# A change to a kernel

A Trainium2 kernel in Tile. Each change is traced through the code before it is run; then its result is given, and at the end why.

## The inputs

From the reference program:

~~~python
kernel_name = 'mk_seq_preln_d1_jaxref_r4_3aadac'
_drawn_inputs = setup_inputs
def setup_inputs(seed: int=0):
    np.random.seed(seed)
    _w = jnp.asarray
    def _L0_attn_setup():
        import jax, jax.numpy as jnp
        import numpy as np
        B, S, D = (4, 256, 512)
        H, G = (16, 2)
        HD = D // H
        def rotate_half(x):
            x1, x2 = (x[..., :x.shape[-1] // 2], x[..., x.shape[-1] // 2:])
            return jnp.concatenate([-x2, x1], axis=-1)
        key = jax.random.key(seed)
        ks = jax.random.split(key, 9)
        scale = 0.02
        return {'x': jax.random.normal(ks[0], (B, S, D), jnp.float32), 'wq': jax.random.normal(ks[1], (D, D), jnp.float32) * scale, 'bq': jnp.zeros((D,), jnp.float32), 'wk': jax.random.normal(ks[2], (D, G * HD), jnp.float32) * scale, 'bk': jnp.zeros((G * HD,), jnp.float32), 'wv': jax.random.normal(ks[3], (D, G * HD), jnp.float32) * scale, 'bv': jnp.zeros((G * HD,), jnp.float32), 'wo': jax.random.normal(ks[4], (D, D), jnp.float32) * scale, 'bo': jnp.zeros((D,), jnp.float32)}
    _L0_attn_in = _L0_attn_setup()
    def _L0_ffn_setup():
        import jax, jax.numpy as jnp
        import numpy as np
        E4M3_MAX = 448.0
        def _quant_e4m3(t):
            amax = jnp.max(jnp.abs(t)).astype(jnp.float32)
            scale = jnp.maximum(amax / E4M3_MAX, 1e-12)
            fp8 = (t.astype(jnp.float32) / scale).astype(jnp.float8_e4m3fn)
            return (fp8, scale)
        def _scaled_mm(a_fp8, b_fp8, sa, sb):
            acc = jnp.matmul(a_fp8.astype(jnp.float32), b_fp8.astype(jnp.float32))
            return (acc * (sa * sb)).astype(jnp.bfloat16)
        key = jax.random.key(seed)
        k1, k2 = jax.random.split(key)
        x = jax.random.normal(k1, (4, 512, 512), dtype=jnp.bfloat16)
        weight = (jax.random.normal(k2, (512, 512), dtype=jnp.bfloat16) * 0.02).astype(jnp.bfloat16)
        return {'x': x, 'weight': weight}
    _L0_ffn_in = _L0_ffn_setup()
    _d = {'L0_attn_x': _L0_attn_in['x'], 'L0_attn_wq': _L0_attn_in['wq'], 'L0_attn_bq': _L0_attn_in['bq'], 'L0_attn_wk': _L0_attn_in['wk'], 'L0_attn_bk': _L0_attn_in['bk'], 'L0_attn_wv': _L0_attn_in['wv'], 'L0_attn_bv': _L0_attn_in['bv'], 'L0_attn_wo': _L0_attn_in['wo'], 'L0_attn_bo': _L0_attn_in['bo'], 'L0_ffn_weight': _L0_ffn_in['weight']}
    _x0 = _d['L0_attn_x']
    _d['L0_attn_x'] = jax.random.normal(jax.random.fold_in(jax.random.key(seed), 1), (2, 2048, 512), dtype=_x0.dtype)
    del _x0
    return _d
def setup_inputs(seed=0):
    import zlib
    import numpy as np
    out = dict(_drawn_inputs(seed))
    spreads = {'L0_attn_bq': (0.0, 0.8),
     'L0_attn_bk': (0.0, 0.8),
     'L0_attn_bv': (0.0, 0.1),
     'L0_attn_bo': (0.0, 0.1)}
    factors = {'L0_attn_wq': 8.0, 'L0_attn_wk': 8.0, 'L0_attn_wv': 8.0}
    for name, (base, spread) in spreads.items():
        noise = np.random.default_rng([zlib.crc32(name.encode()), seed]).standard_normal(out[name].shape)
        drawn = base * np.exp(spread * noise) if base else spread * noise
        out[name] = jnp.asarray(drawn.astype(out[name].dtype))
    for name, factor in factors.items():
        out[name] = (out[name] * factor).astype(out[name].dtype)
    return out
~~~

## The kernel

This version passes the check below.

~~~python
from contextlib import ExitStack
import concourse.bass as bass
import concourse.tile as tile
from concourse import bass_isa, mybir
from concourse._compat import with_exitstack
from concourse.masks import make_identity
F32 = mybir.dt.float32
F32R = mybir.dt.float32r
BF16 = mybir.dt.bfloat16
U32 = mybir.dt.uint32
AF = mybir.ActivationFunctionType
ALU = mybir.AluOpType
AX = mybir.AxisListType
P = 128
HEADS = 16
GROUPS = 2
HD = 32
TB = 512
NT = TB // P
EPS = 1e-5
E4M3_MAX = 448.0
@with_exitstack
def preln_attn_fp8_ffn_kernel(
    ctx: ExitStack,
    tc: tile.TileContext,
    x: bass.AP,
    wq: bass.AP,
    bq: bass.AP,
    wk: bass.AP,
    bk: bass.AP,
    wv: bass.AP,
    bv: bass.AP,
    wo: bass.AP,
    bo: bass.AP,
    w_ffn: bass.AP,
    cos_t: bass.AP,
    sin_t: bass.AP,
    rot_t: bass.AP,
    out: bass.AP,
):
    nc = tc.nc
    B, S, D = x.shape
    NB = S // TB
    NTS = S // P
    NKB = S // TB
    DC = D // P
    NBLK = B * NB
    QUADS = HEADS // 4
    KD = GROUPS * HD
    SCALE = 1.0 / HD
    HB = 256
    HT = HB // P
    HALVES = TB // HB
    ROUND = 4
    ROUNDS = NTS // ROUND
    LEAD = 4
    ON_PE, ON_DVE, OTHER = "PE", "DVE", "other"
    LATER = "later"
    BACK = HB
    const = ctx.enter_context(tc.tile_pool(name="const", bufs=1))
    xpool = ctx.enter_context(tc.tile_pool(name="x", bufs=3))
    keys = ctx.enter_context(tc.tile_pool(name="keys", bufs=1))
    wide = ctx.enter_context(tc.tile_pool(name="wide", bufs=1))
    ppool = ctx.enter_context(tc.tile_pool(name="p", bufs=4))
    papool = ctx.enter_context(tc.tile_pool(name="pa", bufs=4))
    w2 = ctx.enter_context(tc.tile_pool(name="w2", bufs=6))
    cs = ctx.enter_context(tc.tile_pool(name="cs", bufs=1))
    small = ctx.enter_context(tc.tile_pool(name="small", bufs=4))
    dram = ctx.enter_context(tc.tile_pool(name="dram", bufs=1, space=bass.MemoryType.DRAM))
    ps_t = ctx.enter_context(tc.tile_pool(name="ps_t", bufs=1, space=bass.MemoryType.PSUM))
    ps_s = ctx.enter_context(tc.tile_pool(name="ps_s", bufs=1, space=bass.MemoryType.PSUM))
    ps_av = ctx.enter_context(tc.tile_pool(name="ps_av", bufs=1, space=bass.MemoryType.PSUM))
    def t2(name, dtype=F32):
        return w2.tile([P, TB], dtype, tag="w2", name=name)
    spread = [0]
    S_BANKS = 3
    s_next = [0]
    lent = [S_BANKS - 1]
    def s_bank():
        if s_next[0] == lent[0]:
            s_next[0] = (s_next[0] + 1) % S_BANKS
        tag = f"s{s_next[0]}"
        s_next[0] = (s_next[0] + 1) % S_BANKS
        return tag
    def bank(name, dtype=F32):
        shape = [P, TB * 4 // mybir.dt.size(dtype)] if dtype != F32 else [P, TB]
        if attending[0]:
            if lent[0] is None:
                lent[0] = s_next[0]
            return ps_s.tile(shape, dtype, tag=f"s{lent[0]}", name=name)
        if name[:2] in ("pk", "pq"):
            pool, tag = (ps_av, "av") if name[1] == "k" else (ps_s, f"s{S_BANKS - 1}")
            return pool.tile(shape, dtype, tag=tag, name=name)
        spread[0] += 1
        return ps_t.tile(shape, dtype, tag="EO"[spread[0] % 2], name=name)
    def give_back():
        if attending[0] and lent[0] is not None:
            s_next[0] = (lent[0] + 1) % S_BANKS
            lent[0] = None
    x_in = x.rearrange("b (n t p) d -> (b n) p t d", t=NT, p=P)
    y_out = out.rearrange("b (n t p) d -> (b n) p t d", t=NT, p=P)
    def load_x(n, name):
        t = xpool.tile([P, NT, D], F32, tag="x", name=f"x_{name}_{n}")
        nc.sync.dma_start(t, x_in[n])
        return t
    x_kv = {0: load_x(0, "kv")}
    wkv_sb = const.tile([P, DC, 2 * KD], F32, tag="wkv", name="wkv_sb")
    nc.scalar.dma_start(wkv_sb[:, :, :KD], wk.rearrange("(c p) n -> p c n", p=P))
    nc.scalar.dma_start(wkv_sb[:, :, KD:], wv.rearrange("(c p) n -> p c n", p=P))
    bkv_sb = const.tile([2 * KD, 1], F32, tag="bkv", name="bkv_sb")
    bq_sb = const.tile([P, DC], F32, tag="bq", name="bq_sb")
    with nc.allow_non_contiguous_dma(reason="biases onto partitions"):
        nc.scalar.dma_start(bkv_sb[:KD], bk.rearrange("(p o) -> p o", o=1))
        nc.scalar.dma_start(bkv_sb[KD:], bv.rearrange("(p o) -> p o", o=1))
    rot_sb = const.tile([P, P], F32, tag="rot", name="rot_sb")
    nc.scalar.dma_start(rot_sb, rot_t)
    attending = [False]
    def load_tables(n):
        blk = n % NB
        if attending[0] or n == 0:
            csb = cs.tile([P, 2, TB], F32, tag="cs", name=f"cs_{n}")
        else:
            csb = papool.tile([P, 2, TB], F32, tag="pa", name=f"cs_{n}")
        nc.sync.dma_start(csb[:, 0, :], cos_t[:, blk * TB : (blk + 1) * TB])
        nc.sync.dma_start(csb[:, 1, :], sin_t[:, blk * TB : (blk + 1) * TB])
        return csb
    tables = {0: load_tables(0)}
    x_kv[1] = load_x(1, "kv")
    wq_sb = const.tile([P, DC, D], F32, tag="wq", name="wq_sb")
    nc.scalar.dma_start(wq_sb, wq.rearrange("(c p) n -> p c n", p=P))
    with nc.allow_non_contiguous_dma(reason="biases onto partitions"):
        nc.scalar.dma_start(bq_sb, bq.rearrange("(c p) -> p c", p=P))
    tables[1] = load_tables(1)
    x_kv[2] = load_x(2, "kv")
    wo_sb = const.tile([P, DC, D], F32, tag="wo", name="wo_sb")
    ident = const.tile([P, P], F32, tag="ident", name="ident")
    make_identity(nc, ident)
    ident_bf = const.tile([P, P], BF16, tag="ident_bf", name="ident_bf")
    nc.vector.tensor_copy(ident_bf, ident)
    neg_half = const.tile([P, NT], F32, tag="neg_half", name="neg_half")
    nc.gpsimd.memset(neg_half, -0.5)
    ones = const.tile([P, HD], F32, tag="ones", name="ones")
    nc.gpsimd.memset(ones, 1.0)
    sel = const.tile([P, 4, P], F32R, tag="sel", name="sel")
    nc.gpsimd.memset(sel.bitcast(F32), 0.0)
    for j in range(4):
        nc.gpsimd.memset(sel[j * HD : j * HD + 2, j, :].bitcast(F32), -1.0)
    mrow = const.tile([P, HB], F32R, tag="mrow", name="mrow")
    nc.gpsimd.memset(mrow.bitcast(F32), 0.0)
    def layernorm_stats(src, mean, rstd, name, tiles=range(NT)):
        stats = small.tile([P, NT, 6], F32, tag="stats", name=f"stats_{name}")
        mv = small.tile([P, NT, 2], F32, tag="mv", name=f"mv_{name}")
        for i in tiles:
            yield ON_DVE
            nc.vector.bn_stats(stats[:, i, :], src[:, i, :])
            nc.vector.bn_aggr(mv[:, i, :], stats[:, i, :])
        at = slice(tiles[0], tiles[-1] + 1)
        var = small.tile([P, NT], F32, tag="var", name=f"var_{name}")
        engine = nc.gpsimd if attending[0] else nc.vector
        engine.tensor_scalar(var[:, at], mv[:, at, 1], EPS, None, ALU.add)
        engine.tensor_copy(mean[:, at], mv[:, at, 0])
        nc.gpsimd.tensor_tensor(rstd[:, at], var[:, at], neg_half[:, at], ALU.pow)
        if attending[0]:
            yield LATER
            yield OTHER
            yield LATER
    def quantized_scale(amax, scale, inv, name):
        across = bank(f"across_{name}")
        nc.tensor.transpose(across[:1, :P], amax, ident)
        whole = small.tile([1, 1], F32, tag="whole", name=f"whole_{name}")
        nc.vector.tensor_reduce(whole, across[:1, :P], AX.X, ALU.max)
        give_back()
        down = bank(f"down_{name}")
        nc.tensor.matmul(down[:, :1], sel[:1, 0, :].bitcast(F32), whole, start=True, stop=True)
        nc.vector.tensor_scalar(scale, down[:, :1], -1.0 / E4M3_MAX, 1e-12, ALU.mult, ALU.max)
        give_back()
        nc.vector.reciprocal(inv, scale)
    def round_e4m3(dst, v, magic):
        nc.vector.tensor_scalar(
            magic.bitcast(U32), v.bitcast(U32), 0x7F800000, None, ALU.bitwise_and
        )
        nc.vector.tensor_scalar(magic, magic, 2.0**-6, 1.5 * 2.0**20, ALU.max, ALU.mult)
        yield ON_DVE
        nc.vector.tensor_tensor(v, v, magic, ALU.add)
        nc.vector.tensor_tensor(dst, v, magic, ALU.subtract)
    def halves(src, rows, name):
        hi = t2(f"hi_{name}", F32R)
        lo = t2(f"lo_{name}", F32R)
        nc.scalar.copy(hi[:rows], src)
        nc.gpsimd.tensor_tensor(lo[:rows], src, hi[:rows].bitcast(F32), ALU.subtract)
        return hi, lo
    mean1 = const.tile([P, NBLK, NT], F32, tag="mean1", name="mean1")
    rstd1 = const.tile([P, NBLK, NT], F32, tag="rstd1", name="rstd1")
    def normalized(n, xt, xnT, name):
        def normalize(i):
            if attending[0]:
                xn = t2(f"xn_{name}_{i}")
                nc.scalar.activation(
                    xn, xt[:, i, :], AF.Identity, bias=neg_mean[:, i : i + 1]
                )
                nc.scalar.activation(xn, xn, AF.Copy, scale=rstd1[:, n, i : i + 1])
                return xn
            else:
                xn = ppool.tile([P, 2, TB], F32, tag="p", name=f"xn_{name}_{i}")[:, 0, :]
            nc.vector.tensor_scalar(
                xn,
                xt[:, i, :],
                mean1[:, n, i : i + 1],
                rstd1[:, n, i : i + 1],
                ALU.subtract,
                ALU.mult,
            )
            return xn
        if attending[0]:
            neg_mean = small.tile([P, NT], F32, tag="neg_mean", name=f"neg_mean_{name}")
            nc.scalar.mul(neg_mean, mean1[:, n, :], -1.0)
        for i in range(0, NT, 2):
            xn = {}
            for h in (i, i + 1):
                yield OTHER if attending[0] else ON_DVE
                xn[h] = normalize(h)
            for h in (i, i + 1):
                yield ON_PE
                tp = bank(f"tp_{name}_{h}")
                for c in range(DC):
                    nc.tensor.transpose(
                        tp[:, c * P : (c + 1) * P], xn[h][:, c * P : (c + 1) * P], ident
                    )
                nc.scalar.copy(
                    xnT[:, :, h * P : (h + 1) * P], tp.rearrange("p (c t) -> p c t", c=DC)
                )
                give_back()
    def product(dst, lhs, rhs, chunks=DC):
        for c in range(chunks):
            yield ON_PE
            nc.tensor.matmul(dst, lhs(c), rhs(c), start=(c == 0), stop=(c == chunks - 1))
    sign = const.tile([P, 1], F32, tag="sign", name="sign")
    nc.vector.tensor_reduce(sign, rot_sb, AX.X, ALU.add)
    nc.vector.tensor_scalar(sign, sign, -1.0, None, ALU.mult)
    def swapped(q, rows, name):
        t = t2(f"sw_{name}")
        half = HD // 2
        for at in range(0, rows, half):
            to = at ^ half
            nc.sync.dma_start(t[to : to + half, :], q[at : at + half, :])
        return t
    def rotate(t, csb, rows):
        nc.vector.scalar_tensor_tensor(
            t[:rows], t[:rows], sign[:rows], csb[:rows, 1, :], ALU.mult, ALU.mult
        )
    def rotated(q, csb, name):
        yield ON_PE
        r = bank(f"r_{name}")
        nc.tensor.matmul(r, rot_sb, q, start=True, stop=True)
        yield ON_DVE
        u = t2(f"u_{name}")
        nc.vector.tensor_tensor(u, r, csb[:, 1, :], ALU.mult)
        return u
    def rope(dst, q, u, rows, csb):
        nc.gpsimd.tensor_tensor(q[:rows], q[:rows], csb[:rows, 0, :], ALU.mult)
        nc.gpsimd.tensor_tensor(dst, u[:rows], q[:rows], ALU.add)
    stacked = {
        what: keys.tile([P, GROUPS, S], F32R, tag=what, name=what) for what in ("kS", "dkS")
    }
    halves_far = {
        (what, b): dram.tile([KD, 2, S], F32, tag=f"{what}_far_{b}", name=f"{what}_far_{b}")
        for what in ("kS", "dkS")
        for b in range(B)
    }
    vX = {}
    kx = const.tile([KD, BACK + TB], F32, tag="kx", name="kx")
    def stack(dst, src):
        for r, part in enumerate(src):
            nc.sync.dma_start(dst(slice(r * HD, (r + 1) * HD)).bitcast(F32), part)
    def fetch_keys(what, b, g):
        far = halves_far[what, b]
        stack(
            lambda rows: stacked[what][rows, g, :],
            [far[g * HD : (g + 1) * HD, h, :] for h in (0, 0, 1, 1)],
        )
    xnT_far = {
        n: dram.tile([P, DC, TB], F32, tag=f"xnT_far_{n}", name=f"xnT_far_{n}")
        for n in range(1, NBLK)
    }
    def load_xnT(n):
        t = xpool.tile([P, DC, TB], F32, tag="x", name=f"xnT_q_{n}")
        nc.sync.dma_start(t, xnT_far[n])
        return t
    def project_kv(n, xt, xnT, csb):
        b, blk = divmod(n, NB)
        yield from layernorm_stats(xt, mean1[:, n, :], rstd1[:, n, :], f"1_{n}")
        yield from normalized(n, xt, xnT, f"kv_{n}")
        if n > 0:
            nc.sync.dma_start(xnT_far[n], xnT)
        if b not in vX:
            vX[b] = wide.tile([P, NTS, GROUPS, HD], F32, tag="vX", name=f"vX_{b}", bufs=2)
        pk = bank(f"pk_{n}")
        yield from product(pk, lambda c: wkv_sb[:, c, :], lambda c: xnT[:, c, :])
        if blk == 0:
            nc.gpsimd.memset(kx[:, :BACK], 0.0)
        else:
            nc.gpsimd.tensor_copy(kx[:, :BACK], kx[:, TB:])
        kv = t2(f"kv_{n}")
        nc.scalar.activation(kv, pk, AF.Identity, bias=bkv_sb)
        give_back()
        if attending[0]:
            u = swapped(kv, KD, f"k_{n}")
        else:
            u = yield from rotated(kv, csb, f"k_{n}")
        yield ON_PE
        tv = bank(f"tv_{n}")
        for i in range(NT):
            nc.tensor.transpose(tv[:, i * P : (i + 1) * P], kv[:, i * P : (i + 1) * P], ident)
        nc.scalar.copy(
            vX[b][:, blk * NT : (blk + 1) * NT, :, :].rearrange("p i g d -> p i (g d)"),
            tv.rearrange("p (i k) -> p i k", i=NT)[:, :, KD:],
        )
        give_back()
        if attending[0]:
            beside.insert(0, Job(stack_keys(n, kv, u, csb), due=step[0] + 2))
        else:
            yield from stack_keys(n, kv, u, csb)
    def stack_keys(n, kv, u, csb):
        b, blk = divmod(n, NB)
        if attending[0]:
            yield ON_DVE
            rotate(u, csb, KD)
        rope(kx[:, BACK:], kv, u, KD, csb)
        if attending[0]:
            table_users[0] -= 1
        cols = slice(blk * TB, (blk + 1) * TB)
        for what in ("kS", "dkS"):
            yield OTHER
            if what == "kS":
                src = kx[:, BACK:]
            else:
                src = t2(f"dk_{n}")[:KD]
                nc.gpsimd.tensor_tensor(src, kx[:, BACK:], kx[:, :TB], ALU.subtract)
            if attending[0]:
                yield LATER
                yield OTHER
            far = halves_far[what, b]
            for h, part in enumerate(halves(src, KD, f"{what}_{n}")):
                nc.sync.dma_start(far[:, h, cols], part[:KD].bitcast(F32))
            if b == 0:
                far = far.rearrange("(g d) h t -> d h g t", g=GROUPS)
                stack(
                    lambda rows: stacked[what][rows, :, cols],
                    [far[:, h, :, cols] for h in (0, 0, 1, 1)],
                )
        keys_done.add(n)
    keys_done = set()
    table_users = [0]
    q_raw = {}
    def project_q(n, xnT, csb):
        for m in range(QUADS):
            pq = bank(f"pq_{n}_{m}")
            yield from product(
                pq, lambda c, m=m: wq_sb[:, c, m * P : (m + 1) * P], lambda c: xnT[:, c, :]
            )
            raw = wide.tile([P, TB], F32, tag="q", name=f"q_{n}_{m}", bufs=QUADS + 1)
            nc.scalar.activation(raw, pq, AF.Identity, bias=bq_sb[:, m : m + 1])
            give_back()
            if attending[0]:
                u = swapped(raw, P, f"q_{n}_{m}")
                beside.insert(0, Job(turn(n, m, raw, u, csb), due=step[0] + 2))
            else:
                u = yield from rotated(raw, csb, f"q_{n}_{m}")
                rope(raw, raw, u, P, csb)
                q_raw[n, m] = raw
                table_users[0] -= attending[0]
    def turn(n, m, raw, u, csb):
        yield ON_DVE
        rotate(u, csb, P)
        rope(raw, raw, u, P, csb)
        table_users[0] -= 1
        q_raw[n, m] = raw
    quads = [(n, quad) for n in range(NBLK) for quad in range(QUADS)]
    units = [(k, half) for k in range(len(quads)) for half in range(HALVES)]
    qst = {}
    landing = []
    def stack_queries(k):
        n, quad = quads[k]
        hi, lo = halves(q_raw.pop((n, quad)), P, f"q_{n}_{quad}")
        qst[k] = wide.tile([P, 4, TB], F32R, tag="qst", name=f"qst_{k}", bufs=2)
        far = dram.tile([P, 2, TB], F32, tag=f"q_far_{k % 2}", name=f"q_far_{k}")
        for h, part in enumerate((hi, lo)):
            nc.sync.dma_start(far[:, h, :], part.bitcast(F32))
        far = far.rearrange("(j d) h t -> d h j t", j=4)
        read = lambda: stack(
            lambda rows: qst[k][rows, :, :], [far[:, h, :, :] for h in (0, 1, 0, 1)]
        )
        if attending[0]:
            landing.append(read)
        else:
            read()
    def batch(k):
        return quads[k][0] // NB
    def group(k):
        return quads[k][1] // (QUADS // GROUPS)
    split = []
    def split_maxima():
        if split:
            mview, mx = split.pop()
            nc.gpsimd.tensor_tensor(
                mview[:, :, :, 1], mx, mview[:, :, :, 0].bitcast(F32), ALU.subtract
            )
    def scores_for_maxima():
        for u, (k, half) in enumerate(units):
            part = small.tile([P, HT, 4, NKB], F32, tag="part", name=f"part_{u}", bufs=3)
            order = [(i, kb) for i in range(HT) for kb in range(NKB)]
            for i, kb in order if u else sorted(order, key=lambda at: at[1]):
                for j in range(4):
                    s = ps_s.tile([P, TB], F32, tag=s_bank(), name=f"s_{u}_{i}_{kb}_{j}")
                    at = (half * HT + i) * P
                    nc.tensor.matmul(
                        s,
                        qst[k][:, j, at : at + P],
                        stacked["kS"][:, group(k), kb * TB : (kb + 1) * TB],
                        start=True,
                        stop=True,
                    )
                    nc.vector.tensor_reduce(part[:, i, j, kb : kb + 1], s, AX.X, ALU.max)
                    if j == 1:
                        yield u
                if (i, kb) == (HT - 1, NKB - 1):
                    mview = mrow.rearrange("p (i j r) -> p i j r", i=HT, j=4)
                    mx = small.tile([P, HT, 4], F32, tag="mx", name=f"mx_{u}")
                    nc.vector.tensor_reduce(mx, part, AX.X, ALU.max)
                    nc.scalar.copy(mview[:, :, :, 0], mx)
                    split.append((mview, mx))
                yield u
    maxima = {}
    def gather_maxima(u, tp):
        split_maxima()
        for i in range(HT):
            nc.tensor.transpose(
                tp[:, i * P : (i + 1) * P], mrow[:, i * P : (i + 1) * P].bitcast(F32), ident
            )
        mT = wide.tile([P, HB], F32R, tag="mT", name=f"mT_{u}")
        nc.scalar.copy(mT, tp[:, :HB])
        maxima[u] = mT
    mean2 = const.tile([P, NBLK, NT], F32, tag="mean2", name="mean2")
    rstd2 = const.tile([P, NBLK, NT], F32, tag="rstd2", name="rstd2")
    amax2 = const.tile([P, NBLK * NT], F32, tag="amax2", name="amax2")
    y_far = [
        dram.tile([P, NT, D], F32, tag=f"y_far_{n}", name=f"y_far_{n}") for n in range(NBLK - 2)
    ]
    y_near = {}
    def add_bias(xt):
        rows = bo.partition_broadcast(P).unsqueeze(1).broadcast_to([P, NT, D])
        nc.gpsimd.dma_start(out=xt, in_=rows, accum_op=ALU.add)
    def add_output(n, xt, attn, i, dims=range(DC)):
        po = bank(f"po_{n}_{i}_{dims[0]}")
        yield from product(
            po,
            lambda c: attn[:, dims[c], i * P : (i + 1) * P],
            lambda c: wo_sb[:, dims[c], :],
            len(dims),
        )
        yield ON_DVE
        nc.vector.tensor_tensor(xt[:, i, :], po, xt[:, i, :], ALU.add)
        give_back()
    def second_norm(n, xt, tiles=range(NT)):
        yield from layernorm_stats(
            xt, mean2[:, n, :], rstd2[:, n, :], f"2_{n}_{tiles[0]}", tiles
        )
        ends = small.tile([P, NT, 2], F32, tag="ends", name=f"ends_{n}_{tiles[0]}")
        for i in tiles:
            for e, op in enumerate((ALU.max, ALU.min)):
                yield ON_DVE
                nc.vector.tensor_reduce(ends[:, i, e : e + 1], xt[:, i, :], AX.X, op)
        at = slice(tiles[0], tiles[-1] + 1)
        yield ON_DVE
        for e in range(2):
            end = ends[:, at, e]
            nc.gpsimd.tensor_tensor(end, end, mean2[:, n, at], ALU.subtract)
            nc.gpsimd.tensor_tensor(end, end, rstd2[:, n, at], ALU.mult)
        yield LATER
        yield ON_DVE
        nc.vector.tensor_reduce(
            amax2[:, n * NT + tiles[0] : n * NT + tiles[-1] + 1],
            ends[:, at, :],
            AX.X,
            ALU.max,
            apply_absolute_value=True,
        )
    def finish_block(n, attn):
        yield OTHER
        xt = x_res.pop(n)
        for i in range(NT):
            yield from add_output(n, xt, attn, i)
        if n < len(y_far):
            nc.sync.dma_start(y_far[n], xt)
        else:
            y_near[n] = xt
        beside.append(Job(ending(second_norm(n, xt), f"res_{n}")))
        if n == NBLK - 2:
            fetch_y(0, xpool, "x")
            fetch_y(1, wide, "xnT")
            fetch_y(3, wide, "attn", bufs=2)
    def finish_most(n, xt, attn):
        yield OTHER
        for i in range(NT):
            yield from add_output(n, xt, attn, i, range(DC - 1))
    def finish_rest(n, xt, attn, half):
        yield OTHER
        tiles = range(half * HT, (half + 1) * HT)
        for i in tiles:
            yield from add_output(n, xt, attn, i, range(DC - 1, DC))
        beside.append(Job(second_norm(n, xt, tiles)))
        y_near[n] = xt
    def fetch_y(n, pool, tag, **more):
        y_near[n] = pool.tile([P, NT, D], F32, tag=tag, name=f"y_{n}", **more)
        nc.sync.dma_start(y_near[n], y_far[n])
    def fetch_y_over_keys(n, what, g):
        y_near[n] = stacked[what][:, g, :].bitcast(F32).rearrange("p (i d) -> p i d", i=NT)
        nc.sync.dma_start(y_near[n], y_far[n])
    w_scale = const.tile([P, 1], F32, tag="w_scale", name="w_scale")
    wT = const.tile([P, DC, D], BF16, tag="wT", name="wT")
    def prepare_weight(w_all):
        w = [w_all[:, o, :] for o in range(DC)]
        wmax = small.tile([P, DC], F32, tag="wmax", name="wmax")
        for o in range(DC):
            yield ON_DVE
            nc.vector.tensor_reduce(
                wmax[:, o : o + 1], w[o], AX.X, ALU.max, apply_absolute_value=True
            )
        wmax1 = small.tile([P, 1], F32, tag="wmax1", name="wmax1")
        nc.vector.tensor_reduce(wmax1, wmax, AX.X, ALU.max)
        yield LATER
        yield ON_PE
        inv = const.tile([P, 1], F32, tag="winv", name="winv")
        quantized_scale(wmax1, w_scale, inv, "w")
        for o in range(DC):
            yield ON_DVE
            v = t2(f"w_scaled_{o}")
            nc.vector.tensor_scalar(v, w[o], inv, None, ALU.mult)
            magic = t2(f"w_magic_{o}")
            yield from round_e4m3(w[o], v, magic)
            yield ON_PE
            tp = bank(f"wtp_{o}", BF16)[:, :D].rearrange("p (c t) -> p c t", c=DC)
            for c in range(DC):
                nc.tensor.transpose(tp[:, c, :], w[o][:, c * P : (c + 1) * P], ident_bf)
            nc.scalar.copy(wT[:, :, o * P : (o + 1) * P], tp)
            give_back()
    def run(steps):
        for _ in steps:
            pass
    def wide_block(tag, name, bufs=1):
        return wide.tile([P, DC, TB], F32, tag=tag, name=name, bufs=bufs)
    def together(*runs):
        live = list(runs)
        while live:
            for steps, n in list(live):
                for _ in range(n):
                    if next(steps, "end") == "end":
                        live.remove((steps, n))
                        break
    def first(steps, n):
        for _ in range(n):
            if next(steps, "end") == "end":
                return
            yield
    FRONT = 1 + 3 * NT
    MIDDLE = DC + 1
    QUERIES = DC + 2
    scores = scores_for_maxima()
    PART = HT * 2
    with tc.manual_schedule():
        xnT = {
            0: wide_block("xnT", "xnT_kv_0"),
            1: wide_block("attn", "xnT_kv_1", 2),
            2: wide_block("attn", "xnT_kv_2", 2),
            3: wide_block("qst", "xnT_kv_3", 2),
        }
        kv = {n: project_kv(n, x_kv[n], xnT[n], tables[n]) for n in (0, 1)}
        q0 = project_q(0, xnT[0], tables[0])
        run(first(kv[0], FRONT))
        together((kv[0], 1), (first(kv[1], FRONT), 2))
        x_kv[3] = load_x(3, "kv")
        kv[2] = project_kv(2, x_kv[2], xnT[2], load_tables(2))
        queries = first(q0, 1 + QUERIES)
        together((kv[1], 1), (queries, 1), (first(kv[2], FRONT), 2))
        assert (0, 0) in q_raw
        stack_queries(0)
        nc.sync.dma_start(wo_sb, wo.rearrange("(c p) n -> p c n", p=P))
        queries = first(q0, QUERIES)
        together((kv[2], 1), (queries, 1))
        kv[3] = project_kv(3, x_kv[3], xnT[3], load_tables(3))
        together((first(kv[3], FRONT), 2), (first(scores, PART), 1))
        together((first(kv[3], MIDDLE), 1), (first(scores, PART), 1))
        together((kv[3], 1), (first(scores, PART), 1))
        run(first(scores, PART))
        gather_maxima(0, ps_s.tile([P, TB], F32, tag=s_bank(), name="mtp_0"))
    attending[0] = True
    class Job:
        def __init__(self, steps, kind=None, due=0, tables=False):
            self.steps = steps
            self.tables = tables
            self.due = due
            self.kind = kind
            if kind is None:
                self.step()
        def waits(self):
            return self.tables and table_users[0] > 0
        def step(self):
            if self.kind is not None:
                self.tables = False
            self.kind = next(self.steps, None)
            if self.kind == LATER:
                self.due = step[0] + 1
                self.kind = next(self.steps)
    step = [0]
    NEVER = 10**9
    queue = [Job(q0, ON_PE)]
    owner = [queue[0]]
    table_users[0] = QUADS - sum((0, m) in q_raw or m == 0 for m in range(QUADS))
    beside = []
    finishing = []
    attn_of = {}
    def fill(kind, pieces=1):
        for _ in range(pieces):
            ready = [job for job in queue if job.due <= step[0] and not job.waits()]
            if lent[0] is not None:
                ready = [job for job in ready if job is owner[0]]
            able = [
                (jobs, job)
                for jobs, some in ((finishing, finishing[:1]), (queue, ready), (beside, beside))
                for job in some
                if job.kind in (kind, OTHER) and job.due <= step[0]
            ]
            if able:
                do(*able[0])
    def do(jobs, job):
        held = lent[0]
        job.step()
        if held is None and lent[0] is not None:
            owner[0] = job
        if job.kind is None:
            jobs.remove(job)
    without_x = {}
    x_res = {}
    x_taken, x_done, x_asked = [], set(), set()
    def advance():
        ready = [job for job in queue if job.due < NEVER and not job.waits()]
        if lent[0] is not None:
            ready = [owner[0]]
        for jobs, some in ((queue, ready), (beside, list(beside))):
            for job in some[:1]:
                do(jobs, job)
    def take_x(name):
        while len(x_taken) >= 3 and x_taken[-3] not in x_done:
            advance()
        x_taken.append(name)
    def ending(steps, name):
        yield from steps
        x_done.add(name)
    def later(project, n, x, *makes):
        yield OTHER
        made = [make() for make in makes]
        table_users[0] = QUADS if project is project_q else 1
        csb = load_tables(n)
        yield from project(n, x, *made, csb)
    unbiased, biased = [], set()
    def stack_next(u):
        k, half = units[u]
        n, quad = quads[k]
        if half == 0:
            if k + 1 < len(quads) and k + 1 not in qst:
                while quads[k + 1] not in q_raw:
                    advance()
                stack_queries(k + 1)
        b = batch(k)
        if b + 1 < B and n == (b + 1) * NB - 1 and quad == 2 and half == 1:
            while (b + 2) * NB - 1 not in keys_done:
                advance()
            fetch_keys("kS", b + 1, 0)
            fetch_keys("dkS", b + 1, 0)
        if b > 0 and n == b * NB and quad == 0 and half == 0:
            fetch_keys("kS", b, 1)
            fetch_keys("dkS", b, 1)
    def ask(u):
        k, half = units[u]
        for m in unbiased:
            add_bias(x_res[m])
            biased.add(m)
            if m in without_x:
                without_x.pop(m).due = step[0] + 2
        unbiased.clear()
        n, quad = quads[k]
        if half == 0 and quad == 0:
            if NB + n < NBLK:
                m = NB + n
                take_x(f"kv_{m}")
                make = lambda m=m: wide_block("xnT", f"xnT_kv_{m}")
                steps = later(project_kv, m, load_x(m, "kv"), make)
                queue.append(Job(ending(steps, f"kv_{m}"), due=step[0] + 2, tables=True))
            if n + 1 < NBLK:
                take_x(f"q_{n + 1}")
                steps = later(project_q, n + 1, load_xnT(n + 1))
                queue.append(Job(ending(steps, f"q_{n + 1}"), due=step[0] + 2, tables=True))
            if n == NBLK - 2:
                take_x("w")
                w_all = xpool.tile([P, DC, D], BF16, tag="x", name="w_ffn")
                nc.sync.dma_start(w_all, w_ffn.rearrange("(c p) k -> p c k", p=P))
                queue.append(Job(ending(prepare_weight(w_all), "w"), due=step[0] + 2))
        soon = len(queue) <= 2 and u % (QUADS * HALVES) > 0 or n == NBLK - 1
        free = len(x_taken) < 3 or x_taken[-3] in x_done
        if n > 0 and n - 1 not in x_asked and soon and (free or len(queue) <= 1):
            x_asked.add(n - 1)
            take_x(f"res_{n - 1}")
            x_res[n - 1] = load_x(n - 1, "res")
            unbiased.append(n - 1)
            if n == NBLK - 1:
                take_x(f"res_{n}")
                x_res[n] = load_x(n, "res")
                unbiased.append(n)
        if n == NBLK - 1 and quad == 3 and half == 0:
            fetch_y_over_keys(4, "kS", 0)
            fetch_y_over_keys(5, "dkS", 0)
    def finish_heads(u, both, sums):
        k, half = units[u]
        n, quad = quads[k]
        nc.scalar.copy(both[:, 1, :], sums)
        for c in range(HB // P):
            yield ON_DVE
            piece = both[:, 1, c * P : (c + 1) * P]
            nc.vector.reciprocal(piece, piece)
        nc.gpsimd.tensor_tensor(
            attn_of[n][:, quad, half * HB : (half + 1) * HB], both[:, 0, :], both[:, 1, :], ALU.mult
        )
        if n == NBLK - 1:
            if quad == QUADS - 2 and half == HALVES - 1:
                queue.append(Job(finish_most(n, x_res[n], attn_of[n])))
            elif quad == QUADS - 1:
                queue.append(Job(finish_rest(n, x_res[n], attn_of[n], half)))
        elif quad == QUADS - 1 and half == HALVES - 1:
            job = Job(finish_block(n, attn_of.pop(n)))
            if n not in biased:
                job.due = NEVER
                without_x[n] = job
            queue.append(job)
    def columns(u, chunks, probs, av):
        k, half = units[u]
        for kc, p in zip(chunks, probs):
            if kc == NTS - 2 and u + 1 < len(units):
                tp = ps_t.tile([P, 4 * HB], F32, tag="E", name=f"mtp_{u + 1}")
                gather_maxima(u + 1, tp)
            for j in range(4):
                nc.tensor.matmul(
                    av[j * HD : (j + 1) * HD, :],
                    vX[batch(k)][:, kc, group(k), :],
                    p[:, j, :],
                    start=(kc == 0),
                    stop=(kc == NTS - 1),
                    tile_position=(0, j * HD),
                    skip_group_check=True,
                )
    def sum_up(dst, parts, start, stop):
        for i, part in enumerate(parts):
            for j in range(4):
                nc.tensor.matmul(
                    dst[j * HD : (j + 1) * HD, :],
                    ones,
                    part[:, j, :],
                    start=start and i == 0,
                    stop=stop and i == len(parts) - 1,
                    tile_position=(0, j * HD),
                    skip_group_check=True,
                )
    def add_pair(u, kc, a, b):
        far = kc % ROUND == 2
        pa = papool.tile(
            [P, 4, HB],
            F32,
            tag="pa" if far else "pair",
            name=f"pa_{u}_{kc}",
            bufs=4 if far else 2,
        )
        nc.gpsimd.tensor_tensor(pa, a, b, ALU.add)
        return pa
    def probabilities(u, T, kc):
        k, half = units[u]
        if kc < 2:
            for j in range(4):
                nc.tensor.matmul(
                    T[:, j, :],
                    sel[:, j, :],
                    maxima[u],
                    start=(j % 2 == 0),
                    stop=True,
                    skip_group_check=True,
                )
        for j in range(0, 4, 2):
            nc.tensor.matmul(
                T[:, j : j + 2, :],
                stacked["dkS"][:, group(k), kc * P : (kc + 1) * P],
                qst[k][:, j : j + 2, half * HB : (half + 1) * HB],
                start=False,
                stop=True,
                skip_group_check=True,
            )
        p = ppool.tile([P, 4, HB], F32, tag="p", name=f"p_{u}_{kc}")
        nc.scalar.activation(p, T, AF.Exp, scale=SCALE)
        return p
    with tc.manual_schedule():
        for _ in range(LEAD):
            next(scores)
        for u, (k, half) in enumerate(units):
            n, quad = quads[k]
            if half == 0 and quad == 0:
                attn_of[n] = wide.tile(
                    [P, QUADS, TB], F32, tag="attn", name=f"attn_{n}", bufs=2
                )
            stack_next(u)
            banks = [
                ps_t.tile([P, 4, HB], F32, tag="EO"[parity], name=f"T_{u}_{parity}")
                for parity in range(2)
            ]
            far_sums = []
            whole = u == len(units) - 1
            ending_soon = u >= len(units) - 2
            pieces = 2 if ending_soon else 1
            for r in range(ROUNDS):
                chunks = list(range(r * ROUND, (r + 1) * ROUND))
                step[0] += 1
                while r == 1 and landing:
                    landing.pop()()
                if r == 2:
                    ask(u)
                last = r == ROUNDS - 1
                next(scores, None)
                probs = [probabilities(u, banks[kc % 2], kc) for kc in chunks[:2]]
                pair = add_pair(u, chunks[0], *probs)
                next(scores, None)
                if r > 0:
                    fill(ON_PE, pieces)
                probs.append(probabilities(u, banks[0], chunks[2]))
                next(scores, None)
                probs.append(probabilities(u, banks[1], chunks[3]))
                if ending_soon:
                    fill(ON_DVE)
                if not (last and whole):
                    far_sums.append(add_pair(u, chunks[2], *probs[2:]))
                    nc.gpsimd.dma_start(out=far_sums[r], in_=pair, accum_op=ALU.add)
                if r == 2:
                    nc.gpsimd.dma_start(out=far_sums[1], in_=far_sums[0], accum_op=ALU.add)
                fill(ON_PE, pieces)
                next(scores, None)
                split_maxima()
                fill(ON_DVE, 3 if finishing else 2)
                if r == 0:
                    avs = ps_av.tile([P, 2, HB], F32, tag="av", name=f"avs_{u}")
                columns(u, chunks, probs, avs[:, 0, :])
                if u > 0 and r == 0:
                    sum_up(avs[:, 1, :], far_before[1:3], False, False)
                elif u > 0 and r == 1:
                    sum_up(avs[:, 1, :], far_before[3:], False, True)
                    finishing.append(Job(finish_heads(u - 1, both, avs[:, 1, :])))
            both = w2.tile([P, 2, HB], F32, tag="both", name=f"both_{u}", bufs=1)
            nc.scalar.copy(both[:, 0, :], avs[:, 0, :])
            far_before = far_sums
        sums = ps_s.tile([P, TB], F32, tag=s_bank(), name="sums_last")[:, :HB]
        sum_up(sums, [pair, *probs[2:], *far_sums[1:]], True, True)
        finishing.append(Job(finish_heads(u, both, sums)))
        fetch_y_over_keys(2, "kS", 1)
        attending[0] = False
        for jobs in (finishing, queue, beside):
            while jobs:
                jobs[0].step()
                if jobs[0].kind is None:
                    jobs.pop(0)
    xmax = small.tile([P, 1], F32, tag="xmax", name="xmax")
    nc.vector.tensor_reduce(xmax, amax2, AX.X, ALU.max)
    x_scale = small.tile([P, 1], F32, tag="x_scale", name="x_scale")
    x_inv = small.tile([P, 1], F32, tag="x_inv", name="x_inv")
    quantized_scale(xmax, x_scale, x_inv, "x")
    times = const.tile([P, NBLK, NT], F32, tag="times", name="times")
    nc.vector.tensor_scalar(times, rstd2, x_inv, None, ALU.mult)
    plus = const.tile([P, NBLK, NT], F32, tag="plus", name="plus")
    nc.vector.scalar_tensor_tensor(plus, mean2, -1.0, times, ALU.mult, ALU.mult)
    y_scale = small.tile([P, 1], F32, tag="y_scale", name="y_scale")
    nc.vector.tensor_tensor(y_scale, x_scale, w_scale, ALU.mult)
    rounded = {}
    def round_half(n, half):
        v = ppool.tile([P, 2, D], F32, tag="p", name=f"v8_{n}_{half}")
        magic = wide.tile([P, 2, D], F32, tag="qst", name=f"magic_{n}_{half}", bufs=2)
        xq = papool.tile([P, 2, D], BF16, tag="pa", name=f"xq_{n}_{half}")
        for h in range(2):
            i = 2 * half + h
            nc.scalar.activation(
                v[:, h, :],
                y_near[n][:, i, :],
                AF.Identity,
                bias=plus[:, n, i : i + 1],
                scale=times[:, n, i : i + 1],
            )
        run(round_e4m3(xq, v, magic))
        rounded[n, half] = v, xq
    def transposed(n, i):
        xq = rounded[n, i // 2][1]
        tp = ps_s.tile([P, DC, P], BF16, tag=f"s{i % 2}", name=f"xtp_{n}_{i}")
        for c in range(DC):
            nc.tensor.transpose(tp[:, c, :], xq[:, i % 2, c * P : (c + 1) * P], ident_bf)
        xqT = w2.tile([P, DC, P], BF16, tag="w2", name=f"xqT_{n}_{i}")
        nc.scalar.copy(xqT, tp)
        return xqT
    def multiplied(n, i, xqT):
        v = rounded[n, i // 2][0]
        py = ps_t.tile([P, D], F32, tag="EO"[i % 2], name=f"py_{n}_{i}")
        for c in range(DC):
            nc.tensor.matmul(py, xqT[:, c, :], wT[:, c, :], start=(c == 0), stop=(c == DC - 1))
        y = w2.tile([P, D], BF16, tag="w2", name=f"y_{n}_{i}")
        nc.scalar.activation(y, py, AF.Copy, scale=y_scale)
        nc.vector.tensor_tensor(v[:, i % 2, :], y_near[n][:, i, :], y, ALU.add)
        if i % 2:
            nc.sync.dma_start(y_out[n][:, i - 1 : i + 1, :], v)
    with tc.manual_schedule():
        tiles = [(n, i) for n in range(NBLK) for i in range(NT)]
        AHEAD = 4
        for n, i in tiles[:AHEAD:2]:
            round_half(n, i // 2)
        ready = transposed(0, 0)
        for at, (n, i) in enumerate(tiles):
            if i % 2 == 0 and at + AHEAD < len(tiles):
                m, j = tiles[at + AHEAD]
                round_half(m, j // 2)
            ahead = transposed(*tiles[at + 1]) if at + 1 < len(tiles) else None
            multiplied(n, i, ready)
            ready = ahead
_INS = [
    "L0_attn_x",
    "L0_attn_wq",
    "L0_attn_bq",
    "L0_attn_wk",
    "L0_attn_bk",
    "L0_attn_wv",
    "L0_attn_bv",
    "L0_attn_wo",
    "L0_attn_bo",
    "L0_ffn_weight",
]
_OUTS = [((2, 2048, 512), "float32")]
def _tables(seq):
    import numpy as np
    exponent = np.arange(0, HD, 2, dtype=np.float32) / np.float32(HD)
    inv_freq = np.float32(1.0) / np.power(np.float64(2500), exponent).astype(np.float32)
    freqs = np.outer(inv_freq, np.arange(seq, dtype=np.float32)).astype(np.float32)
    freqs = np.tile(freqs, (P // (HD // 2), 1))
    rot = np.zeros((P, P), np.float32)
    for m in range(P):
        lower = m % HD < HD // 2
        rot[m + HD // 2 if lower else m - HD // 2, m] = -1.0 if lower else 1.0
    return {"cos": np.cos(freqs), "sin": np.sin(freqs), "rot": rot}
def kernel(**inputs):
    import numpy as _np
    import concourse.bacc as _bacc
    import concourse.tile as _tile
    from concourse import mybir as _mybir
    from concourse.bass_utils import run_bass_kernel_spmd as _run
    nc = _bacc.Bacc("TRN2", target_bir_lowering=False, num_devices=1)
    arrays, args = {}, []
    given = {name: inputs[name] for name in _INS}
    given.update(_tables(inputs["L0_attn_x"].shape[1]))
    for name, a in given.items():
        a = _np.ascontiguousarray(a)
        arrays[f"in_{name}_dram"] = a
        args.append(nc.dram_tensor(f"in_{name}_dram", a.shape, _mybir.dt.from_np(a.dtype), kind="ExternalInput").ap())
    for i, (shape, dtype) in enumerate(_OUTS):
        dt = _mybir.dt.from_np(_np.dtype(dtype))
        args.append(nc.dram_tensor(f"out_{i}_dram", shape, dt, kind="ExternalOutput").ap())
    with _tile.TileContext(nc) as tc:
        preln_attn_fp8_ffn_kernel(tc, *args)
    r = _run(nc, [arrays], core_ids=[0])
    return r.results[0]["out_0_dram"]
~~~

## The check

Each version is built for the chip and then run in the instruction-level simulator with its race detector on. The run must end, and the outputs must be finite and agree with the reference within bounds. A version can fail by a data race, a semaphore race, a deadlock, NaN or inf, wrong values, a read of memory that it has not written, or a refusal by the build. The simulator fills memory that was never written with NaN and refuses most reads of bytes that still belong to an earlier tile. Tile gives a tile its slot at its first write; tiles of one tag take their slots in the order in which the code first writes them, while other ready work may be reordered; a deadlock over slots is found when the kernel is built.

## Change 1, to the kernel above

~~~diff
--- before.py
+++ after.py
@@ -719,16 +719,16 @@
         if n == NBLK - 1 and quad == 3 and half == 0:
             fetch_y_over_keys(4, "kS", 0)
             fetch_y_over_keys(5, "dkS", 0)
-    def finish_heads(u, both, sums):
+    def finish_heads(u, av, sums):
         k, half = units[u]
         n, quad = quads[k]
-        nc.scalar.copy(both[:, 1, :], sums)
         for c in range(HB // P):
             yield ON_DVE
-            piece = both[:, 1, c * P : (c + 1) * P]
+            piece = sums[:, c * P : (c + 1) * P]
             nc.vector.reciprocal(piece, piece)
-        nc.gpsimd.tensor_tensor(
-            attn_of[n][:, quad, half * HB : (half + 1) * HB], both[:, 0, :], both[:, 1, :], ALU.mult
+        yield ON_DVE
+        nc.vector.tensor_tensor(
+            attn_of[n][:, quad, half * HB : (half + 1) * HB], av, sums, ALU.mult
         )
         if n == NBLK - 1:
             if quad == QUADS - 2 and half == HALVES - 1:
@@ -757,6 +757,8 @@
                     tile_position=(0, j * HD),
                     skip_group_check=True,
                 )
+    def in_one(u):
+        return 0 <= u < len(units) - 3
     def sum_up(dst, parts, start, stop):
         for i, part in enumerate(parts):
             for j in range(4):
@@ -833,6 +835,9 @@
                 next(scores, None)
                 probs = [probabilities(u, banks[kc % 2], kc) for kc in chunks[:2]]
                 pair = add_pair(u, chunks[0], *probs)
+                if last and not whole or r < 2 and in_one(u - 1):
+                    far, at = (far_sums, 1) if last else (far_before, r + 2)
+                    nc.gpsimd.dma_start(out=far[at], in_=far[at - 1], accum_op=ALU.add)
                 next(scores, None)
                 if r > 0:
                     fill(ON_PE, pieces)
@@ -844,7 +849,7 @@
                 if not (last and whole):
                     far_sums.append(add_pair(u, chunks[2], *probs[2:]))
                     nc.gpsimd.dma_start(out=far_sums[r], in_=pair, accum_op=ALU.add)
-                if r == 2:
+                if r == 2 and whole:
                     nc.gpsimd.dma_start(out=far_sums[1], in_=far_sums[0], accum_op=ALU.add)
                 fill(ON_PE, pieces)
                 next(scores, None)
@@ -853,17 +858,17 @@
                 if r == 0:
                     avs = ps_av.tile([P, 2, HB], F32, tag="av", name=f"avs_{u}")
                 columns(u, chunks, probs, avs[:, 0, :])
-                if u > 0 and r == 0:
+                if u > 0 and r == 0 and not in_one(u - 1):
                     sum_up(avs[:, 1, :], far_before[1:3], False, False)
-                elif u > 0 and r == 1:
+                elif u > 0 and r == (2 if in_one(u - 1) else 1):
                     sum_up(avs[:, 1, :], far_before[3:], False, True)
-                    finishing.append(Job(finish_heads(u - 1, both, avs[:, 1, :])))
-            both = w2.tile([P, 2, HB], F32, tag="both", name=f"both_{u}", bufs=1)
-            nc.scalar.copy(both[:, 0, :], avs[:, 0, :])
+                    finishing.append(Job(finish_heads(u - 1, av, avs[:, 1, :])))
+            av = w2.tile([P, HB], F32, tag="av", name=f"av_{u}", bufs=1)
+            nc.scalar.copy(av, avs[:, 0, :])
             far_before = far_sums
         sums = ps_s.tile([P, TB], F32, tag=s_bank(), name="sums_last")[:, :HB]
         sum_up(sums, [pair, *probs[2:], *far_sums[1:]], True, True)
-        finishing.append(Job(finish_heads(u, both, sums)))
+        finishing.append(Job(finish_heads(u, av, sums)))
         fetch_y_over_keys(2, "kS", 1)
         attending[0] = False
         for jobs in (finishing, queue, beside):
~~~

### Trace

**Step 1. The hunks in order.**
- H1, `finish_heads`: takes `av` instead of `both`. The ScalarE copy of `sums` is gone, `nc.vector.reciprocal` now works in place on `sums`, one more `yield ON_DVE` is added, and the product moves from GpSimd to VectorE.
- H2: new `in_one(u)`, true for 0 <= u < len(units) - 3.
- H3: a new accumulate DMA after the first `add_pair` of a round, indices `far[at]`, `far[at - 1]`, tag "pa".
- H4: the old r == 2 DMA runs only when `whole`.
- H5: `sum_up` runs at r == 2 on `far_before[3:]` alone for `in_one`; `both` (2 KiB) becomes `av` [P, HB] (1 KiB), w2 tag "av", bufs=1.
- H6: the last `finish_heads` gets `av`.

**Step 2. Constants.** B=2, S=2048, NB=4, NBLK=8, QUADS=4, HALVES=2, so there are 64 units. ROUNDS=4. `in_one` holds for 0 to 60.

**Step 3. Does each denominator still contain every term?** Each `far_sums[r]` holds chunks 4r+2 and 4r+3, plus the pair by DMA.

Unit 0: in_one(-1) is false, so nothing happens at r=0 or r=1. At r=3, `last and not whole` gives far_sums, at=1, when the list holds three entries: f1 += f0.

Unit 1: r=0 gives at=2, f2 += f1; r=1 gives at=3, f3 += f2; r=2 runs `sum_up(avs[:, 1, :], far_before[3:], False, True)`, and f3 is the complete sum.

Middle unit 30 repeats unit 1 for unit 29 and then does its own f1 += f0 at r=3. Unit 61 still serves unit 60 this way.

Unit 62 serves 61: in_one(61) is false, so r=0 sums f1 and f2 and r=1 sums f3. Since f1 already took f0 at r=3 of unit 61, it is complete. Unit 63 serves 62 likewise. Unit 63 itself: `r == 2 and whole` does f1 += f0, and the tail sums pair, probs[2:], f1, f2. No term is lost or counted twice.

**Step 4. Are the accumulate DMAs ordered?** The Trainium skill's DMA page warns that an accumulate reads its destination and writes later, with nothing holding the bytes, so an earlier DMA's semaphore must be waited for. At unit 1 r=1, f3 has pending writes from `out=far_sums[r], in_=pair`, and f2 from f2 += f1. All are tile operands, so Tile tracks the read and write histories and emits those waits on the GpSimd issue. These waits depend only on DMAs issued earlier on the same queue, so no cycle forms.

**Step 5. Does the longer life of far tiles break tag "pa", bufs=4?** Each unit takes four slots in rotation.
- Unit 1 r=0 reuses f0's slot; f0's last read is the DMA at unit 0 r=3.
- r=1 reuses f1's; its last read is the DMA at unit 1 r=0.
- r=2 reuses f2's; its last read was at r=1, issued before.
- r=3 reuses f3's; its last reader is `sum_up` at the end of r=2, and `far_sums.append(add_pair(...))` at r=3 comes later in code.

Every slot's last reader stands before the next first write. At unit 62, r=1 reuses f1, read by `sum_up` at the end of r=0. No slot deadlock.

**Step 6. Is `avs[:, 1, :]` overwritten or accumulated on stale data at r=2?** avs is 512 fp32, exactly one bank. At r=0, kc=0, `start=(kc == 0)` on the four quadrants clears the written bits of the whole bank in each. Later `columns` writes set bits only on columns 0..255. With start=False at r=2, the single part per j finds clear bits and overwrites. Nothing after kc=0 has start=True, so nothing disturbs it. For unit 0 the half is never written, and `u > 0` guards its only consumer.

**Step 7. New engine accesses.** The reciprocal reads and writes fp32 in PSUM on VectorE, allowed for 4-byte dtypes. The product has `av` in SBUF and `sums` in PSUM: one PSUM tensor input, which is the limit the skill's PSUM page gives. GpSimd no longer touches the product, so no illegal PSUM operand appears.

Collision: TensorE keeps accumulating columns 0..255 of the same bank while VectorE works on 256..511. Both are slices of one tile, and Tile serializes same-bank pairs of two engines. VectorE writes do not change written bits, so accumulation of `avs[:, 0, :]` continues correctly.

**Step 8. Is the finishing job done before av and avs are replaced?** Both have bufs=1. For in_one the job is appended at the end of r=2; the constructor runs to the first yield. At r=3 `fill(ON_DVE, 3 if finishing else 2)` gives three steps, finishing first: recip 0, recip 1, product plus the queue append. Three yields, three steps, all before the last `columns` and before `av = w2.tile(...)`. The job holds the previous unit's `av`, bound at r=2 before reassignment. For non-in_one the job is appended at r=1 and three steps at r=2 finish it.

The last job, on `sums_last`, is drained by the `for jobs in (finishing, queue, beside)` loop, with `av` of unit 63. Its reciprocal writes a live tile of its own, so no alias exists.

**Step 9. Does the later completion starve or reorder other jobs?** `finish_block` was queued at r=2 after `ask(u)`; it is now queued at r=3, still after that ask and before the next one. Queue order is therefore unchanged against kv, q and w. One VectorE filling step per unit goes from other jobs: roughly 6 remain per unit, 48 per block, against about 30 needed (statistics 4, turns 4, output adds 4, second norm about 14, and keys).

Could `x_asked` miss a block through `len(queue) <= 2`? TensorE steps, the larger part of the queue, are untouched at 7 per unit, so the margin stays. `stack_next` and `take_x` force progress with `advance()`. `finish_most` comes from unit 61, outside in_one, so its timing is as before. A small residual doubt remains here, since the exact queue lengths were not counted for every unit.

**Step 10. Names and space.** `av` shadows only as a parameter in `columns` and `finish_heads`; the outer `av` is assigned at the end of unit 0 and first read in unit 1. No printed use of `both` remains except the loop variable-free removed lines. Space falls by 1 KiB.

**Step 11. Weighing.** No fault was found. The riskiest access is the in-place reciprocal in the accumulating bank, closed by the tile-level bank serialization and by start=True occurring only at `kc == 0`. Next is the DMA chain over "pa" slots, closed by `far, at = (far_sums, 1) if last else (far_before, r + 2)` with readers ahead of reuse. The forecast is that the version passes.

Verdict before the run: it passes the check (chance of passing: 85 in 100).

### Result

The version deadlocked.

~~~text
DeadlockException: Deadlock detected!
Tile attn_3_8122 (needed by I-8686, InstTensorTensor from kernel.py::730) is waiting for a slot of tag 'attn' of pool 'wide' (bufs=2); all of that tag's slots are held by attn_1_3178, attn_2_5640.
If the tiles on a line above must be live at the same time, raise bufs= for their tag or give some of them another tag.
  line 978, in kernel: with _tile.TileContext(nc) as tc:
~~~

## Trying a fix

I-8686 is the product in `finish_heads` that first writes `attn_3_8122`; both `attn` slots are held by `attn_1_3178` and `attn_2_5640`. `finish_block(1)` must read `attn_1` fully before unit 25, r=3. The added `yield ON_DVE` makes three finishing steps, so `fill(ON_DVE, 3 if finishing else 2)` leaves other jobs six steps per unit, formerly seven. Counted through, block 0's `second_norm` is unfinished at `ask(19)` to `ask(21)`, so `free` is false; res_1 is loaded only at `ask(22)`, biased at `ask(23)`, due at unit 24, r=0. At unit 25, r=3 the fourth token tile's `add_output` is still unissued, behind I-8686. The seventh step must return. A fourth piece while finishing supplies it and keeps the new yield; a third `attn` buffer would cost 8 KiB per partition.

~~~diff
--- before.py
+++ after.py
@@ -855,5 +855,5 @@
                 next(scores, None)
                 split_maxima()
-                fill(ON_DVE, 3 if finishing else 2)
+                fill(ON_DVE, 4 if finishing else 2)
                 if r == 0:
                     avs = ps_av.tile([P, 2, HB], F32, tag="av", name=f"avs_{u}")
~~~

Recounted with four pieces, block 0's second norm ends at unit 20, r=0, `ask(20)` loads res_1, and `finish_block(1)` ends at unit 24, r=3, four rounds before `attn_3` is written. Blocks 2 and 3 repeat that phase; later blocks lack key projections, so have more room. The patch adds no space. The risk is the last blocks, where `prepare_weight` shares the fills and only a rough count was made, or a value fault that the deadlock hid. Chance of passing: 87 in 100.

The patched version passed the check.

The pass confirms that the patch cures the deadlock and the outputs hold, in the simulator; the patched version was not run on a chip. The round counts, hand-made, and the separate hunks were not tested alone. No part of the change is given up; a finishing round may issue one more step before `columns`. The order still rests on counting: a wait for `finish_block(n - 2)` ahead of the first product into `attn_of[n]` would state it, as long as that job's `due` is no longer `NEVER`, because `advance()` skips such a job.

## Why change 1 failed

The deciding rule is that tag `attn` has bufs=2, so block n's tile can be first written only after every read of block n-2's tile, and a read that itself waits behind that write closes a cycle. Here the fourth token tile's matmuls need a score bank that VectorE reductions traced behind I-8686 must first free. No line keeps those reads ahead of the write; only the pace of the fills does. The passing kernel protected it with a two-step `finish_heads` at r=2, which left one of three VectorE fills to other work.

`beside` comes last in `fill`, so the lost step falls mainly on `second_norm` there. Its end is what sets `x_done`, and `ask` looks once per unit. A small lag thus grows into whole units: loading the residual, adding the bias and `due = step[0] + 2` each follow the one before. Restoring the step brings the load forward by two units.

On a chip. The build stops while the instructions are being ordered, so no program exists and nothing reaches a chip.

The trace in hindsight. Step 9 went wrong. It met the lost step, compared totals ("roughly 6 remain per unit, 48 per block, against about 30 needed") and closed on spare capacity. The listed work does total about 27, but a total does not show that `finish_block(1)` finishes before unit 25's product.

Its "the margin stays" for `len(queue) <= 2` looked at one test of two: `free` also asks whether the residual taken earlier is in `x_done`, and that depends on VectorE steps through `second_norm`. Its appeal to `advance()` does not help in time: `stack_next` waits only for queries and keys, and the `take_x` for `res_1` is reached only after the tests in `ask` have let the load through.

Steps 5 and 8 checked slots of "pa" and of `av` and `avs`; no step visited `tag="attn", name=f"attn_{n}", bufs=2`. Step 8's own count, three steps used at r=3, already showed that the round left no VectorE step for the queue.

To carry over. When a change adds a step to a job served first from a fixed per-round budget, count what is left for the other jobs round by round, and check that, in a tag with bufs=N, no reader of a tile is left waiting behind the first write of the Nth tile after it.
